# A change to a kernel

A Trainium2 kernel in raw Bass for eight cores. Each change is traced through the code before it is run; then its result is given, and at the end why.

## The inputs

From the reference program:

~~~python
kernel_name = 'mk_sandwich_d1_jaxref_1024_ee7b4f'
~~~

The reference program's inputs, by name, type and shape, before any split over the cores:

~~~text
L0_attn_x: float32 [8, 2048, 1024]
L0_attn_wq: float32 [1024, 1024]
L0_attn_wk: float32 [1024, 1024]
L0_attn_wv: float32 [1024, 1024]
L0_attn_wgq: float32 [1024, 512]
L0_attn_wgk: float32 [1024, 512]
L0_attn_wgv: float32 [1024, 512]
L0_attn_r_out_w: float32 [512, 1024]
L0_attn_gate_local_w: float32 [16, 64]
L0_attn_gate_remote_w: float32 [16, 64]
L0_attn_w_out: float32 [1024, 1024]
L0_ffn_packed_weight: int32 [262144]
L0_ffn_weight_scale: float32 [1]
L0_ffn_bias: float32 [1024]
~~~

## The kernel

This version passes the check below. Parts that the changes do not touch are left out, as marked.

~~~python
import contextlib
import numpy as np
import concourse.bass as bass
import concourse.mybir as mybir
from concourse.bass_utils import run_bass_kernel_spmd
from concourse.alu_op_type import AluOpType as OP
F32 = mybir.dt.float32
BF16 = mybir.dt.bfloat16
I32 = mybir.dt.int32
AF = mybir.ActivationFunctionType
AX = mybir.AxisListType.X
S = 2048
D = 1024
NT = 16
ND = 4
NSLOT = NT * ND
NEG = -1.0e30
MAGIC = 12582912.0
NUNIT = 24
def projection(i):
    return i if i < 8 else i + 4
class Count:
    def __init__(self, sem):
        self.sem = sem
        self.n = 0
    def inc(self, instr):
        self.n += 1
        instr.then_inc(self.sem, 1)
        return self.n
def build_program():
    nc = bass.Bass("TRN2", target_bir_lowering=False, detect_race_conditions=False)
    def hbm_in(name, shape, dt=F32):
        return nc.dram_tensor(name, shape, dt, kind="ExternalInput").ap()
# ... lines 34 to 51 left out
    y_h = nc.dram_tensor("y", [S, D], F32, kind="ExternalOutput").ap()
    def scratch(name, shape):
        return nc.dram_tensor(name, shape, F32, kind="Internal").ap()
# ... lines 55 to 61 left out
    sb = lambda name, shape, dt=F32: es.enter_context(nc.sbuf_tensor(name, shape, dt))
    sem = lambda name: es.enter_context(nc.semaphore(name))
    def generation(*tensors):
        with contextlib.ExitStack() as g:
            return [g.enter_context(nc.sbuf_tensor(*t)) for t in tensors]
    def region(name, size, *generations):
        out = [generation(*g) for g in generations]
        sb(name, [128, size])
        return out
    with es:
        ident = sb("identt", [128, 128])
# ... lines 73 to 80 left out
        col = lambda i, n=1: sm[:, i:i + n]
# ... lines 82 to 94 left out
        h_sum, (tern, Gp), (_, yo0, yo1, y1c, kT) = region(
            "RS", 8192,
            [(f"S{i}", [128, 4, 512], F32) for i in range(1, 5)],
            [("tern", [128, 8, 1024], BF16), ("Gp", [128, 4, 1024], F32)],
            [("ternk", [128, 4096], F32)] + [(f"yo{i}", [128, D], F32) for i in range(2)]
            + [("yone2", [128, D], F32), ("kT", [128, 8, 128], BF16)])
        yo = (yo0, yo1)
# ... lines 102 to 110 left out
        ao, y1 = ao_y1[0:2], (*ao_y1[2:4], y1c)
# ... lines 112 to 132 left out
        xs, mix, remg, z = (xs0, xs1), (mx0, mx1), (rm0, rm1), (z0, z1)
# ... lines 134 to 138 left out
        ppS = es.enter_context(nc.psum_tensor("ppS", [128, 4, 512], F32))
        psum = [ppS[:, i] for i in range(4)]
        psum += [es.enter_context(nc.psum_tensor(f"pp{i}", [128, 512], F32))[:] for i in range(4, 8)]
        c_st = 0
        c_mv = 48
        c_rs = 56
        c_nb = 60
        c_mx, c_sum = 64, 72
        c_l, c_r, c_nm = 80, 96, 112
        c_d, c_s, c_amax, c_t, c_fsc = 120, 121, 122, 123, 124
        ws_col, eps = col(126), col(127)
        low = col(88)
        unmagic = col(89)
        c_nb2 = 104
        d_id, d_small, d_gw = sem("d_id"), sem("d_small"), sem("d_gw")
        d_x = [sem(f"d_x{i}") for i in range(4)]
        d_wl = [sem(f"d_wl{i}") for i in range(2)]
        d_wr = [sem(f"d_wr{i}") for i in range(2)]
        d_vB = [sem(f"d_vB{i}") for i in range(4)]
        d_wg, d_wm, d_pk = sem("d_wg"), sem("d_wm"), sem("d_pk")
        d_gp = sem("d_gp")
        d_st = [sem(f"d_st{i}") for i in range(4)]
        d_gr = [sem(f"d_gr{i}") for i in range(2)]
# ... lines 162 to 168 left out
        d_y = [sem(f"d_y{i}") for i in range(2)]
# ... lines 170 to 173 left out
        p_sc, p_pt, p_pv, p_w = sem("p_sc"), sem("p_pt"), sem("p_pv"), sem("p_w")
        p_kT, p_f = sem("p_kT"), sem("p_f")
# ... lines 176 to 179 left out
        a_exp, a_pt, a_ao, a_rs2 = sem("a_exp"), sem("a_pt"), sem("a_ao"), sem("a_rs2")
        a_rs3, a_kT, a_rs4, a_n4 = sem("a_rs3"), sem("a_kT"), sem("a_rs4"), sem("a_n4")
        v_st1 = sem("v_st1")
        v_step, v_var1, v_h, v_pool, v_wg = (sem("v_step"), sem("v_var1"), sem("v_h"),
                                             sem("v_pool"), sem("v_wg"))
        v_eps, v_zero, v_wgc = sem("v_eps"), sem("v_zero"), sem("v_wgc")
        v_c11, v_c22, v_c12, v_s1, v_s3 = (sem("v_c11"), sem("v_c22"), sem("v_c12"), sem("v_s1"),
                                           sem("v_s3"))
        v_ls, v_lp, v_gr, v_rm = sem("v_ls"), sem("v_lp"), sem("v_gr"), sem("v_rm")
        v_nm, v_p2, v_r, v_mix = sem("v_nm"), sem("v_p2"), sem("v_r"), sem("v_mix")
        v_var2, v_y1, v_var3, v_k = sem("v_var2"), sem("v_y1"), sem("v_var3"), sem("v_k")
        v_z, v_var4, v_nb4 = sem("v_z"), sem("v_var4"), sem("v_nb4")
        g_sc, g_vd, g_y = sem("g_sc"), sem("g_vd"), sem("g_y")
        g_t, g_tv, g_s2, g_s4 = sem("g_t"), sem("g_tv"), sem("g_s2"), sem("g_s4")
        g_pk, g_tern, v_pk = sem("g_pk"), sem("g_tern"), sem("v_pk")
        def width(bk):
            return 64 * (bk + 1)
        def off(bk):
            return 32 if bk < 7 else 0
        def chunks(bk):
            return [min(128, width(bk) - 128 * c) for c in range((bk + 2) // 2)]
        def sync_program(E):
            def load_x(t):
                if t >= 4:
                    E.wait_ge(v_h, t - 3)
                E.dma_start(out=x_ring[t % 4][:], in_=x_h[128 * t:128 * (t + 1), :]
                            ).then_inc(d_x[t % 4], 16)
# ... lines 207 to 218 left out
            def load_vB(n, t):
                E.dma_start(out=t[:], in_=wv_h[n]).then_inc(d_vB[n], 16)
            load_x(0)
            E.dma_start(out=ident[:], in_=ident_h).then_inc(d_id, 16)
            load_w(0, 0)
            load_x(1)
# ... lines 225 to 271 left out
            def load_pk(i):
                if i:
                    E.wait_ge(v_pk, 4 * i)
                E.dma_start(out=pk0[:], in_=packed_h[:, 2 * i:2 * i + 2]).then_inc(d_pk, 16)
# ... lines 276 to 285 left out
            def load_k(T):
                E.dma_start(out=k_ring[T % 4][:], in_=k_d[T]).then_inc(d_k[T % 4], 16)
            def load_v(T):
                E.dma_start(out=v_ring[T % 4][:], in_=v_d[T]).then_inc(d_v[T % 4], 16)
            def load_q(T):
                E.dma_start(out=q_ring[T % 2][:], in_=q_d[T]).then_inc(d_q[T % 2], 16)
            def load_rem(T):
                E.dma_start(out=remg[T % 2][:], in_=rem_d[T]).then_inc(d_rm[T % 2], 16)
            def load_xs(T):
                E.dma_start(out=xs[T % 2][:], in_=x_h[128 * T:128 * (T + 1), :]
                            ).then_inc(d_xs[T % 2], 16)
            def store_rem(bk):
                for mp in range(4):
                    n = 4 * bk + mp
                    E.wait_ge(v_rm, n + 1)
                    E.dma_start(out=rem_d[2 * bk:2 * bk + 2, :, 256 * mp:256 * (mp + 1)
                                          ].rearrange("t p n -> p t n"),
                                in_=rst[n % 2][:]).then_inc(d_rs[n % 2], 16)
# ... lines 304 to 346 left out
            def store_y(f):
                E.wait_ge(g_y, f + 1)
                E.dma_start(out=y_h[128 * f:128 * (f + 1), :], in_=yo[f % 2][:]
                            ).then_inc(d_y[f % 2], 16)
            for T in range(2, NT):
                E.wait_ge(p_sc, 4 * ND * (T - 1))
                if T >= 3:
                    load_k(T)
                load_q(T)
                if T >= 3:
                    E.wait_ge(p_pv, ND * (T - 1))
                    if T >= 4:
                        E.wait_ge(g_vd, T - 3)
                    load_v(T)
                E.wait_ge(v_mix, 2 * (T - 1))
                load_rem(T)
                if T >= 3:
                    E.wait_ge(v_y1, T - 2)
                    load_xs(T - 1)
                if T >= 6:
                    store_y(T - 6)
            for f in range(NT - 6, NT):
                if f == NT - 6:
                    E.wait_ge(v_y1, NT - 2)
                    load_xs(NT - 1)
                store_y(f)
            for i in range(2):
                E.wait_ge(d_y[i], 16 * 8)
        def tensor_program(E):
            def transpose_h(t):
                E.wait_ge(v_h, t + 1)
                if t:
                    E.wait_ge(a_hT, 2 * t)
                for half in range(2):
                    for r in range(4):
                        c = 4 * half + r
                        i = E.matmul(psum[6 + half][:, 128 * r:128 * (r + 1)],
                                     h_tm[t % 2][:, 128 * c:128 * (c + 1)], ident[:],
                                     is_transpose=True, start=True, stop=True)
                    i.then_inc(p_hT, 1)
            def factors(u, p):
                P, r = divmod(u, 12)
                block = lambda tb, kh: hfm[:, 2 * P + tb, 4 * kh:4 * kh + 4]
                a = {1: block(0, 0), 2: block(0, 1), 3: h_sum[3], 4: block(1, 1), 5: h_sum[0], 6: h_sum[1],
                     7: h_sum[2]}[p]
                if r >= 8:
                    return a, {1: vB11, 2: vB21, 3: vB22, 4: v_sum[3], 5: v_sum[0], 6: v_sum[1],
                               7: v_sum[2]}[p]
                raw, total = w_raw[r % 2], w_sum[r % 2]
                return a, {1: raw[:, 0], 2: raw[:, 1], 3: raw[:, 3], 4: total[:, 3],
                           5: total[:, 0], 6: total[:, 1], 7: total[:, 2]}[p]
            def wait_weights(u, p):
# ... lines 399 to 412 left out
                else:
                    E.wait_ge(g_t, 4 * i + {5: 1, 6: 2, 7: 3, 4: 4}[p])
            def product(u, p, bank, start, done):
                wait_weights(u, p)
                a, b = factors(u, p)
# ... lines 418 to 428 left out
            def piece(u, p, bank, j, done):
                a, b = factors(u, p)
                cols = slice(128 * j, 128 * (j + 1))
                for k in range(4):
                    i = E.matmul(bank[:, cols], b[:, k], a[:, k, cols], start=(j == 0 and k == 0),
                                 stop=(j == 3 and k == 3), skip_group_check=True)
                if j == 3:
                    i.then_inc(done, 1)
            def bank_x(u):
                return psum[u % 2]
            def bank_y(u):
                return psum[2 + u % 2]
            def bank_z(u):
                return psum[3 if u == 1 else 4]
            def product_4(u):
                E.wait_ge(a_u3, u + 1)
                product(u, 4, bank_x(u), False, p_4)
            def product_3(u):
                E.wait_ge(v_c22, u + 1)
                product(u, 3, bank_y(u), False, p_3)
# ... lines 449 to 485 left out
            def latents():
                E.wait_ge(d_wg, 32)
                E.wait_ge(v_pool, 16)
                E.wait_ge(a_hT, 32)
                for bank, w in ((6, wgk_s), (7, wgv_s)):
                    for c in range(4):
                        for k in range(8):
                            i = E.matmul(psum[bank][:, 64 * c:64 * c + 64],
                                         w[:, k, 128 * c:128 * (c + 1)], pooled[:, k],
                                         start=(k == 0), stop=(k == 7))
                    i.then_inc(p_gkv, 1)
            def fold():
                E.wait_ge(d_wm, 32)
                E.wait_ge(a_gkv, 4)
                for ib in range(8):
                    if ib >= 2:
                        E.wait_ge(a_m, ib - 1)
                    for c in range(4):
                        i = E.matmul(psum[4 + ib % 2][:, 128 * c:128 * (c + 1)],
                                     wgqT_s[:, c, 128 * ib:128 * (ib + 1)], gkbd[:, c],
                                     start=True, stop=True)
                    i.then_inc(p_m, 1)
            def folded_values(c):
                for half in range(2):
                    n = 2 * c + half
                    if n == 0:
                        E.wait_ge(a_c21, NUNIT)
                        E.wait_ge(v_c12, NUNIT)
                    if n >= 3:
                        E.wait_ge(a_gp, n - 2)
                    E.matmul(psum[n % 3], gvbd[:, c], rout_s[:, c, 512 * half:512 * (half + 1)],
                             start=True, stop=True).then_inc(p_gp, 1)
# ... lines 518 to 606 left out
            def transpose_p(d, pair):
                t = d // ND
                E.wait_ge(g_sc, 2 * d + pair + 1)
                if d or pair:
                    E.wait_ge(a_pt, 2 * d + pair)
                else:
                    E.wait_ge(v_ls, NT)
                for hi in range(2):
                    for s in range(0 if t else 1, 2):
                        i = E.matmul(psum[4][:, 256 * hi + 128 * s:256 * hi + 128 * (s + 1)],
                                     Pb[d % 2][:, 2 * pair + hi, 128 * s:128 * (s + 1)], ident[:],
                                     is_transpose=True, start=True, stop=True)
                i.then_inc(p_pt, 1)
            def values(d):
                t, q = divmod(d, ND)
                E.wait_ge(a_pt, 2 * d + 2)
                if q == 0:
                    E.wait_ge(d_v[t % 4], 16 * (t // 4 + 1))
                    if t >= 2:
                        E.wait_ge(g_vd, t - 1)
                if d == 0:
                    E.wait_ge(a_lpT, NT)
                elif d % 2 == 0:
                    E.wait_ge(v_mix, d // 2)
                for pair in range(2):
                    p = 2 * q + pair
                    if t >= 2:
                        E.wait_ge(v_p2, 2 * (d - 2 * ND) + pair + 1)
                    for term in range(max(0, 1 - t), 3 if t >= 2 else 2):
                        for hi in range(2):
                            v = (v_ring[(t - 1) % 4], v_ring[(t - 2 if t >= 2 else t) % 4],
                                 v_diff[t % 2])[term]
                            probs = P2[pair][:, hi] if term == 2 else PT[pair][:, hi, term]
                            i = E.matmul(psum[5][64 * hi:64 * hi + 64,
                                                 128 * (p % 4):128 * (p % 4) + 128],
                                         v[:, 128 * p + 64 * hi:128 * p + 64 * hi + 64], probs,
                                         start=(term == max(0, 1 - t)),
                                         stop=(term == (2 if t >= 2 else 1)),
                                         tile_position=(0, 64 * hi))
                i.then_inc(p_pv, 1)
            def out_proj(w, half, *ks):
                for k in ks:
                    if k == 0:
                        E.wait_ge(v_mix, 2 * w + 1)
                        if w or half:
                            E.wait_ge(a_ao, 2 * w + half)
                        else:
                            E.wait_ge(d_wo, 32)
                            E.wait_ge(v_rm, 32)
                    if k == 4:
                        E.wait_ge(v_mix, 2 * w + 2)
                    wo = (wo_b if k >= 4 else wo_a)[:, k % 4, 512 * half:512 * (half + 1)]
                    i = E.matmul(psum[6], mix[w % 2][:, k], wo, start=(k == 0), stop=(k == 7))
                    if k == 7:
                        i.then_inc(p_w, 1)
            def transpose_k(e, half):
                if half:
                    E.wait_ge(a_kT, 2 * e + 1)
                else:
                    E.wait_ge(v_k, e + 1)
                    if e:
                        E.wait_ge(v_z, 2 * e)
                for r in range(4):
                    c = 4 * half + r
                    i = E.matmul(psum[7][:, 128 * r:128 * (r + 1)], u[:, 128 * c:128 * (c + 1)],
                                 ident[:], is_transpose=True, start=True, stop=True)
                i.then_inc(p_kT, 1)
            def ffn(f, half):
                E.wait_ge(a_kT, 2 * f + 2)
                if half:
                    E.wait_ge(v_z, 2 * f + 1)
                if f == 0 and half == 0:
                    E.wait_ge(g_tern, 16)
                for ic in range(8):
                    i = E.matmul(psum[7], kT[:, ic], tern[:, ic, 512 * half:512 * (half + 1)],
                                 start=(ic == 0), stop=(ic == 7))
                i.then_inc(p_f, 1)
            for d in range(ND * (NT + 3)):
                t, q = divmod(d, ND)
                w, e, f = t - 1, t - 2, t - 3
                dense, first, second = 0 <= w < NT, 0 <= e < NT, 0 <= f
                if d < NSLOT:
                    scores(d)
                lo = 4 * (q % 2)
                if dense:
                    out_proj(w, q // 2, lo)
                if 1 <= d <= NSLOT:
# ... lines 694 to 703 left out
                    out_proj(w, q // 2, lo + 3)
                if second and q == 0:
                    transpose_k(f, 1)
                if second and q in (1, 2):
                    ffn(f, q - 1)
                if first and q == 3:
                    transpose_k(e, 0)
                if 1 <= d <= NSLOT:
                    values(d - 1)
        def vector_program(E):
            step = Count(v_step)
            def chained(instr):
                E.wait_ge(v_step, step.inc(instr))
            def bn(c, src, half):
                return E.bn_stats(sm[:, c_st + 12 * c + 6 * half:c_st + 12 * c + 6 * half + 6],
                                  src[:, 512 * half:512 * (half + 1)])
            def aggregate(c):
                return E.bn_aggr(col(c_mv + 2 * c, 2), sm[:, c_st + 12 * c:c_st + 12 * c + 12])
            E.memset(eps, 1.0e-5).then_inc(v_eps, 1)
# ... lines 723 to 726 left out
            def statistics(t):
                xr = x_ring[t % 4]
                E.wait_ge(d_x[t % 4], 16 * (t // 4 + 1))
                if t:
                    E.wait_ge(v_var1, t)
                bn(0, xr, 0)
                bn(0, xr, 1).then_inc(v_st1, 1)
            def variance(t):
                E.wait_ge(v_st1, t + 1)
                if t:
                    E.wait_ge(a_rs1, t)
                aggregate(0).then_inc(v_var1, 1)
            def normalise(t):
                E.wait_ge(a_rs1, t + 1)
                chained(E.scalar_tensor_tensor(col(c_nb), col(c_mv), -1.0, col(c_rs), OP.mult,
                                               OP.mult))
                if t >= 2:
                    E.wait_ge(p_hT, 2 * (t - 1))
                E.tensor_scalar(h_tm[t % 2][:], x_ring[t % 4][:], col(c_rs), col(c_nb), OP.mult,
                                OP.add).then_inc(v_h, 1)
            def ln1(t):
                statistics(t)
                variance(t)
                normalise(t)
            def pool(t):
                E.wait_ge(a_hT, 2 * t + 2)
                j = t % 4
                E.reduce_sum(pooled[:, :, 4 * t:4 * t + 4],
                             hfm[:, t // 4, :, 128 * j:128 * (j + 1)].rearrange(
                                 "p k (s q) -> p k s q", q=32), axis=AX).then_inc(v_pool, 1)
# ... lines 757 to 790 left out
            def scale(u):
                return 0.125 if u % 12 < 4 else 1.0
            def block_11(u):
                E.wait_ge(p_2, u + 1)
                E.wait_ge(a_u1, u + 1)
                if u:
                    E.wait_ge(d_st[0], 16 * u)
                E.scalar_tensor_tensor(stage[0][:], psum[3 if u == 1 else 4], scale(u), U1[:],
                                       OP.mult, OP.add).then_inc(v_c11, 1)
            def block_22(u):
                E.wait_ge(p_5, u + 1)
                E.wait_ge(a_u3, u + 1)
                if u:
                    E.wait_ge(d_st[2], 16 * u)
                E.scalar_tensor_tensor(stage[2][:], psum[2 + u % 2], scale(u), U3[:],
                                       OP.mult, OP.add).then_inc(v_c22, 1)
            def block_12(u):
                E.wait_ge(p_3, u + 1)
                E.wait_ge(a_u2, u + 1)
                if u:
                    E.wait_ge(d_st[3], 16 * u)
                E.scalar_tensor_tensor(stage[3][:], psum[2 + u % 2], scale(u), U2[:],
                                       OP.mult, OP.add).then_inc(v_c12, 1)
# ... lines 814 to 845 left out
            def unpack(n):
                i, pos = divmod(n, 4)
                E.wait_ge(d_pk, 16 * (i + 1))
                if n:
                    E.wait_ge(g_pk, n)
                E.tensor_scalar(pk_t[:], pk0[:], 2 * pos, 3, OP.logical_shift_right, OP.bitwise_and
                                ).then_inc(v_pk, 1)
# ... lines 853 to 888 left out
            def gate_remote(bk, mp):
                n = 4 * bk + mp
                E.wait_ge(p_r, n + 1)
                if mp == 0:
                    E.wait_ge(d_grb[bk % 2], 32 * (bk // 2 + 1))
                if n >= 2:
                    E.wait_ge(d_rs[n % 2], 16 * (n // 2))
                E.tensor_tensor(rst[n % 2][:],
                                psum[6 + n % 2].rearrange("p (t n) -> p t n", t=2),
                                grb[bk % 2][:, :, 256 * mp:256 * (mp + 1)], OP.mult
                                ).then_inc(v_rm, 1)
# ... lines 900 to 920 left out
            def factor(d):
                t, q = divmod(d, ND)
                c = c_r + 4 * (d % 2)
                E.wait_ge(a_exp, 4 * d + 4)
                if d >= 2:
                    E.wait_ge(g_sc, 2 * d - 2)
                chained(E.reciprocal(col(c, 4), col(c_l + 4 * (d % 2), 4)))
                E.tensor_tensor(col(c, 4), col(c, 4), gl_s[:, t, 4 * q:4 * q + 4], OP.mult
                                ).then_inc(v_r, 1)
            def newest(d, pair):
                E.wait_ge(a_pt, 2 * d + pair + 1)
                E.wait_ge(p_pv, d)
                E.tensor_tensor(P2[pair][:], PT[pair][:, :, 1],
                                bass.AP(lower, 0, [[128, 128], [0, 2], [1, 128]]), OP.mult
                                ).then_inc(v_p2, 1)
            def mix_half(J):
                t, half = divmod(J, 2)
                E.wait_ge(p_pv, 2 * J + 2)
                if half == 0:
                    E.wait_ge(d_rm[t % 2], 16 * (t // 2 + 1))
                if t >= 2:
                    E.wait_ge(p_w, 2 * (t - 1))
                E.tensor_tensor(mix[t % 2][:, 4 * half:4 * half + 4].rearrange("p m n -> p (m n)"),
                                psum[5], remg[t % 2][:, 512 * half:512 * (half + 1)], OP.add
                                ).then_inc(v_mix, 1)
            def residual(e):
                E.wait_ge(a_rs2, e + 1)
                E.scalar_tensor_tensor(col(c_nb2 + e % 3), col(c_mv + 2), -1.0, col(c_rs + 1),
                                       OP.mult, OP.mult)
                if e >= 3:
                    E.wait_ge(g_y, e - 2)
                E.wait_ge(d_xs[e % 2], 16 * (e // 2 + 1))
                E.scalar_tensor_tensor(y1[e % 3][:], ao[e % 2][:], col(c_rs + 1), xs[e % 2][:],
                                       OP.mult, OP.add).then_inc(v_y1, 1)
            def centre(e):
                E.wait_ge(v_var3, e + 1)
                if e:
                    E.wait_ge(p_kT, 2 * e)
                chained(E.tensor_scalar(u[:], y1[e % 3][:], col(c_mv + 4), None, OP.subtract))
            def quantize(e):
                chained(E.reduce_max(col(c_amax), u[:], axis=AX, apply_absolute_value=True))
                E.wait_ge(a_rs3, e + 1)
                chained(E.tensor_scalar(col(c_d), col(c_amax), col(c_rs + 2), 1.0e-5, OP.mult,
                                        OP.max))
                chained(E.reciprocal(col(c_s), col(c_d)))
                chained(E.tensor_scalar(col(c_s), col(c_s), col(c_rs + 2), 127.0, OP.mult, OP.mult))
                E.tensor_scalar(u[:], u[:], col(c_s), MAGIC, OP.mult, OP.add).then_inc(v_k, 1)
                E.tensor_scalar(col(c_fsc + e % 2), col(c_d), ws_col, None, OP.mult)
            def ffn_out(f, half):
                hs = slice(512 * half, 512 * (half + 1))
                E.wait_ge(p_f, 2 * f + half + 1)
                if f >= 2:
                    E.wait_ge(a_n4, f - 1)
                E.scalar_tensor_tensor(z[f % 2][:, hs], psum[7], col(c_fsc + f % 2),
                                       bias_bc[:, hs], OP.mult, OP.add).then_inc(v_z, 1)
            for d in range(ND * (NT + 4)):
                t, q = divmod(d, ND)
                w, e, f, g = t - 1, t - 2, t - 3, t - 4
                dense, first, second, third = 0 <= w < NT, 0 <= e < NT, 0 <= f < NT, 0 <= g < NT
                if d % 2 and 3 <= d <= NSLOT + 1:
                    mix_half((d - 3) // 2)
                if d < NSLOT:
                    shift(d, 0)
                    shift(d, 1)
                if q == 0 and first:
                    E.wait_ge(a_ao, 2 * e + 2)
                    chained(bn(1, ao[e % 2], 1))
                    aggregate(1).then_inc(v_var2, 1)
                if q == 1 and third:
                    E.wait_ge(a_rs4, g + 1)
                    chained(E.scalar_tensor_tensor(col(c_t), col(c_mv + 6), -1.0, col(c_rs + 3),
                                                   OP.mult, OP.mult))
                    E.tensor_tensor(col(c_nb + 3), col(c_t), col(c_nb2 + g % 3), OP.add
                                    ).then_inc(v_nb4, 1)
                if q == 1 and first:
                    E.wait_ge(v_y1, e + 1)
                    bn(2, y1[e % 3], 0)
                if q == 2 and second:
                    ffn_out(f, 0)
                if q == 3 and second:
                    ffn_out(f, 1)
                if 2 * ND < d <= NSLOT:
                    newest(d - 1, 0)
# ... lines 1004 to 1009 left out
                if q == 1 and first:
                    chained(bn(2, y1[e % 3], 1))
                    aggregate(2).then_inc(v_var3, 1)
                    centre(e)
                if q == 2 and first:
                    quantize(e)
                if q == 3 and second:
                    E.wait_ge(v_z, 2 * f + 2)
                    bn(3, z[f % 2], 0)
                    chained(bn(3, z[f % 2], 1))
                    aggregate(3).then_inc(v_var4, 1)
                if q == 3 and dense:
                    E.wait_ge(a_ao, 2 * w + 1)
                    bn(1, ao[w % 2], 0)
                if d in (1, 2):
                    unpack(13 + d)
                if t == 0:
                    gate_remote(6 + q // 2, 2 * (q % 2))
                    gate_remote(6 + q // 2, 2 * (q % 2) + 1)
        def scalar_program(E):
            lns = Count(a_ln)
            def rsqrt(c, done):
                E.wait_ge(a_ln, lns.inc(E.activation(col(c_rs + c), col(c_mv + 2 * c + 1), AF.Ln,
                                                     bias=eps)))
                E.activation(col(c_rs + c), col(c_rs + c), AF.Exp, scale=-0.5).then_inc(done, 1)
            def rs1(t):
                E.wait_ge(v_var1, t + 1)
                if t:
                    E.wait_ge(v_h, t)
                rsqrt(0, a_rs1)
            def hT_out(t):
                for half in range(2):
                    E.wait_ge(p_hT, 2 * t + half + 1)
                    E.copy(hfm[:, t // 4, 4 * half:4 * half + 4, 128 * (t % 4):128 * (t % 4) + 128],
                           psum[6 + half][:].rearrange("p (k n) -> p k n", n=128)
                           ).then_inc(a_hT, 1)
            def scale(u):
                return 0.125 if u % 12 < 4 else 1.0
            def partial(u, out, done, taken, freed):
                E.wait_ge(done, u + 1)
                if u:
                    E.wait_ge(freed, u)
                E.activation(out[:], psum[u % 2], AF.Copy, scale=scale(u)).then_inc(taken, 1)
            def block_21(u):
                E.wait_ge(p_4, u + 1)
                if u:
                    E.wait_ge(d_st[1], 16 * u)
                E.activation(stage[1][:], psum[u % 2], AF.Copy, scale=scale(u)).then_inc(a_c21, 1)
            def store(u, n, done):
                P, r = divmod(u, 12)
                rows, half = int(n in (1, 2)), int(n in (2, 3))
                E.wait_ge(done, u + 1)
                if r >= 8:
                    out = v_d[8 * P + 4 * rows + r - 8, :, 512 * half:512 * (half + 1)]
# ... lines 1064 to 1103 left out
            def latents_out():
                E.wait_ge(v_zero, 1)
                for j, dst in ((0, gkbd), (1, gvbd)):
                    E.wait_ge(p_gkv, j + 1)
                    for hp in range(2):
                        rows = slice(64 * hp, 64 * hp + 64)
                        E.activation(dst[rows, :, 64 * hp:64 * hp + 64],
                                     psum[6 + j][rows, 0:256].rearrange("p (c n) -> p c n", n=64),
                                     AF.Copy, scale=1.0 / 32.0).then_inc(a_gkv, 1)
            def fold_out():
                for ib in range(8):
                    E.wait_ge(p_m, ib + 1)
                    E.copy(MW[:, ib, 32:544].rearrange("p (n h) -> p h n", h=8),
                           psum[4 + ib % 2][:].rearrange("p (h n) -> p h n", n=64)
                           ).then_inc(a_m, 1)
            def folded_values_out(c):
                for half in range(2):
                    n = 2 * c + half
                    E.wait_ge(p_gp, n + 1)
                    E.wait_ge(d_st[n % 4], 16 * (NUNIT + n // 4))
                    E.copy(stage[n % 4][:], psum[n % 3]).then_inc(a_gp, 1)
                    E.wait_ge(a_gp, n + 1)
                    E.dma_start(out=g_d[2 * c:2 * c + 2, :, 512 * half:512 * (half + 1)
                                        ].rearrange("h n o -> (h n) o"), in_=stage[n % 4][:]
                                ).then_inc(d_st[n % 4], 16)
# ... lines 1129 to 1134 left out
            def latent_exp(t):
                w = width(t // 2)
                E.wait_ge(v_ls, t + 1)
                E.activation(gtmp[:], gtmp[:], AF.Exp, scale=-1.0).then_inc(a_le, 1)
                E.activation(lp[t % 2][:, 0:w], lp[t % 2][:, 0:w], AF.Exp, scale=0.125
                             ).then_inc(a_le, 1)
            def latents_T_out(t):
# ... lines 1142 to 1156 left out
                if bk >= 2:
                    E.wait_ge(d_gr[bk % 2], 16 * (bk // 2))
                E.copy(grT[bk % 2][:, b], psum[3][0:16, 0:128]).then_inc(a_grT, 1)
            for t in range(NT):
                latent_exp(t)
# ... lines 1162 to 1166 left out
            def exps(d, pair):
                n = 256 if d >= ND else 128
                for hi in range(2):
                    j = 2 * pair + hi
                    E.wait_ge(v_nm, 2 * d + pair + 1)
                    if d >= 2:
                        E.wait_ge(p_pt, 2 * d - 2)
                    E.activation(Pb[d % 2][:, j, 256 - n:256], ppS[:, j, 384 - n:384],
                                 AF.Exp, bias=col(c_nm + 4 * (d % 2) + j),
                                 accum_out=col(c_l + 4 * (d % 2) + j)).then_inc(a_exp, 1)
            def p_out(d, pair):
                E.wait_ge(p_pt, 2 * d + pair + 1)
                if d:
                    E.wait_ge(p_pv, d)
                src = psum[4].rearrange("p (h s n) -> p h s n", s=2, n=128)
                if d >= ND:
                    E.copy(PT[pair][:], src).then_inc(a_pt, 1)
                else:
                    E.copy(PT[pair][:, :, 1], src[:, :, 1]).then_inc(a_pt, 1)
            def attn_out(w, half):
                E.wait_ge(p_w, 2 * w + half + 1)
                if w >= 2:
                    E.wait_ge(v_y1, w - 1)
                E.copy(ao[w % 2][:, 512 * half:512 * (half + 1)], psum[6]).then_inc(a_ao, 1)
            def kT_out(e, half):
                E.wait_ge(p_kT, 2 * e + half + 1)
                if e:
                    E.wait_ge(p_f, 2 * e)
                E.activation(kT[:, 4 * half:4 * half + 4],
                             psum[7].rearrange("p (c n) -> p c n", n=128), AF.Identity,
                             bias=unmagic).then_inc(a_kT, 1)
            for d in range(ND * (NT + 4)):
                t, q = divmod(d, ND)
                w, e, f, g = t - 1, t - 2, t - 3, t - 4
                dense, first, second, third = 0 <= w < NT, 0 <= e < NT, 0 <= f < NT, 0 <= g < NT
                if d < NSLOT:
                    exps(d, 0)
                if 1 <= d <= NSLOT:
                    p_out(d - 1, 0)
                if d < NSLOT:
                    exps(d, 1)
                if 1 <= d <= NSLOT:
                    p_out(d - 1, 1)
                if q == 0 and first:
                    E.wait_ge(v_var2, e + 1)
                    rsqrt(1, a_rs2)
                if q == 0 and third:
                    E.wait_ge(v_var4, g + 1)
                    if g:
                        E.wait_ge(a_n4, g)
                    rsqrt(3, a_rs4)
                if q == 0 and second:
                    kT_out(f, 1)
                if q == 1 and dense:
                    attn_out(w, 0)
                if q == 1 and third:
                    E.wait_ge(v_nb4, g + 1)
                    if g >= 2:
                        E.wait_ge(d_y[g % 2], 16 * (g // 2))
                    E.activation(yo[g % 2][:], z[g % 2][:], AF.Identity, scale=col(c_rs + 3),
                                 bias=col(c_nb + 3)).then_inc(a_n4, 1)
                if q == 2 and first:
                    E.wait_ge(v_var3, e + 1)
                    rsqrt(2, a_rs3)
                if q == 3 and dense:
                    attn_out(w, 1)
                if q == 3 and first:
                    kT_out(e, 0)
        def gpsimd_program(E):
            def weight_sums(i):
                slot = i % 2
                b11, b21, b12, b22 = [w_raw[slot][:, c] for c in range(4)]
                t1, t2, t3, t4 = [w_sum[slot][:, c] for c in range(4)]
                E.wait_ge(d_wl[slot], 16 * (i // 2 + 1))
                E.wait_ge(d_wr[slot], 16 * (i // 2 + 1))
                if i >= 2:
                    E.wait_ge(p_3, projection(i - 2) + 1)
                E.tensor_tensor(t1, b12, b11, OP.subtract).then_inc(g_t, 1)
                E.wait_ge(g_t, 4 * i + 1)
                E.tensor_tensor(t2, b22, t1, OP.subtract).then_inc(g_t, 1)
                E.tensor_tensor(t3, b22, b12, OP.subtract).then_inc(g_t, 1)
                E.wait_ge(g_t, 4 * i + 3)
                E.tensor_tensor(t4, b21, t2, OP.subtract).then_inc(g_t, 1)
# ... lines 1250 to 1276 left out
            def unpack(n):
                i, pos = divmod(n, 4)
                out = tern[:, 2 * i:2 * i + 2, 256 * pos:256 * (pos + 1)]
                E.wait_ge(v_pk, n + 1)
                if n == 0:
                    E.wait_ge(p_3, NUNIT)
                E.tensor_copy(out, pk_t[:]).then_inc(g_pk, 1)
                E.wait_ge(g_pk, n + 1)
                E.tensor_scalar(out, out, 1.0, None, OP.subtract).then_inc(g_tern, 1)
# ... lines 1286 to 1289 left out
                weight_sums(i)
            value_weight_sums()
            weight_sums(8)
            weight_sums(9)
            sums(1)
            for i in range(10, 16):
                weight_sums(i)
            for n in range(14):
                unpack(n)
            for d in range(ND * (NT + 4)):
                t, q = divmod(d, ND)
                n = 256 if t else 128
                if d < NSLOT:
                    E.wait_ge(v_r, d + 1)
                    for j in range(4):
                        i = E.tensor_scalar(Pb[d % 2][:, j, 256 - n:256], Pb[d % 2][:, j, 256 - n:256],
                                            col(c_r + 4 * (d % 2) + j), None, OP.mult)
                        if j % 2:
                            i.then_inc(g_sc, 1)
                if d in (1, 2):
                    unpack(13 + d)
                T, g = t + 1, t - 4
                if q == 3 and 2 <= T < NT:
                    E.wait_ge(d_v[T % 4], 16 * (T // 4 + 1))
                    if T >= 4:
                        E.wait_ge(p_pv, ND * (T - 1))
                    E.tensor_tensor(v_diff[T % 2][:], v_ring[T % 4][:], v_ring[(T - 2) % 4][:],
                                    OP.subtract).then_inc(g_vd, 1)
                if q == 1 and 0 <= g:
                    E.wait_ge(a_n4, g + 1)
                    E.tensor_tensor(yo[g % 2][:], yo[g % 2][:], y1[g % 3][:], OP.add
                                    ).then_inc(g_y, 1)
        with nc.Block() as block:
            @block.tensor
            def _(E):
                tensor_program(E)
            @block.vector
            def _(E):
                vector_program(E)
            @block.scalar
            def _(E):
                scalar_program(E)
            @block.gpsimd
            def _(E):
                gpsimd_program(E)
            @block.sync
            def _(E):
                sync_program(E)
    return nc
def _host_constants():
    ident = np.eye(128, dtype=np.float32)
    r = np.arange(128)[:, None]
    upper = (np.arange(128)[None, :] > r).astype(np.int32)
    lower = (r <= np.arange(128)[None, :]).astype(np.float32)
    n = np.repeat(np.arange(8), 8)[None, :]
    even = np.where(n <= r // 32, 0.0, NEG)
    odd = np.where(n <= 4 + r // 32, 0.0, NEG)
    return ident, upper, lower, np.concatenate([even, odd], axis=1).astype(np.float32)
# ... lines 1348 to 1352 left out
    ident, upper, lower, lmask = _host_constants()
    def by_blocks(w):
        return np.ascontiguousarray(f32(w).reshape(2, 4, 128, 2, 4, 128).transpose(4, 2, 3, 0, 1, 5)
                                    ).reshape(4, 128, 4, 512)
    def by_row(w):
        k = w.shape[0] // 128
        return np.ascontiguousarray(f32(w).reshape(k, 128, w.shape[1]).transpose(1, 0, 2))
# ... lines 1360 to 1375 left out
        ident=ident, upper=upper, lowerT=lower, lmask=lmask,
# ... lines 1377 to 1383 left out
~~~

## The check

Each version is built for the chip and then run in the instruction-level simulator with its race detector on. The run must end, and the outputs must be finite and agree with the reference within bounds. A version can fail by a data race, a semaphore race, a deadlock, NaN or inf, wrong values, a read of memory that it has not written, or a refusal by the build. The simulator fills memory that was never written with NaN and refuses most reads of bytes that still belong to an earlier tile.

## Change 1, to the kernel above

~~~diff
--- before.py
+++ after.py
@@ -149,6 +149,7 @@
         ws_col, eps = col(126), col(127)
         low = col(88)
         unmagic = col(89)
+        f_bank = {(13, 0): 7, (13, 1): 1, (14, 0): 4, (14, 1): 5, (15, 0): 0, (15, 1): 1}
         c_nb2 = 104
         d_id, d_small, d_gw = sem("d_id"), sem("d_small"), sem("d_gw")
         d_x = [sem(f"d_x{i}") for i in range(4)]
@@ -188,6 +189,7 @@
         v_ls, v_lp, v_gr, v_rm = sem("v_ls"), sem("v_lp"), sem("v_gr"), sem("v_rm")
         v_nm, v_p2, v_r, v_mix = sem("v_nm"), sem("v_p2"), sem("v_r"), sem("v_mix")
         v_var2, v_y1, v_var3, v_k = sem("v_var2"), sem("v_y1"), sem("v_var3"), sem("v_k")
+        v_yl, a_yl = sem("v_yl"), sem("a_yl")
         v_z, v_var4, v_nb4 = sem("v_z"), sem("v_var4"), sem("v_nb4")
         g_sc, g_vd, g_y = sem("g_sc"), sem("g_vd"), sem("g_y")
         g_t, g_tv, g_s2, g_s4 = sem("g_t"), sem("g_tv"), sem("g_s2"), sem("g_s4")
@@ -365,13 +367,17 @@
                     load_xs(T - 1)
                 if T >= 6:
                     store_y(T - 6)
-            for f in range(NT - 6, NT):
-                if f == NT - 6:
-                    E.wait_ge(v_y1, NT - 2)
-                    load_xs(NT - 1)
+            E.wait_ge(v_y1, NT - 2)
+            load_xs(NT - 1)
+            for f in range(NT - 6, NT - 1):
                 store_y(f)
-            for i in range(2):
-                E.wait_ge(d_y[i], 16 * 8)
+            for half in range(2):
+                E.wait_ge(a_yl, half + 1)
+                E.dma_start(out=y_h[128 * (NT - 1):128 * NT, 512 * half:512 * (half + 1)],
+                            in_=yo[(NT - 1) % 2][:, 512 * half:512 * (half + 1)]
+                            ).then_inc(d_y[(NT - 1) % 2], 16)
+            E.wait_ge(d_y[0], 16 * 8)
+            E.wait_ge(d_y[1], 16 * 9)
         def tensor_program(E):
             def transpose_h(t):
                 E.wait_ge(v_h, t + 1)
@@ -681,7 +687,50 @@
                     i = E.matmul(psum[7], kT[:, ic], tern[:, ic, 512 * half:512 * (half + 1)],
                                  start=(ic == 0), stop=(ic == 7))
                 i.then_inc(p_f, 1)
-            for d in range(ND * (NT + 3)):
+            def ending():
+                L = NT - 1
+                out_proj(L, 0, 0, 1)
+                transpose_p(NSLOT - 1, 0)
+                out_proj(L, 0, 2, 3)
+                transpose_p(NSLOT - 1, 1)
+                transpose_k(L - 2, 1)
+                values(NSLOT - 1)
+                E.wait_ge(a_exp, 4 * NSLOT)
+                for k in range(4):
+                    E.matmul(psum[0], mix[L % 2][:, k], wo_a[:, k, 512:1024], start=(k == 0),
+                             stop=False)
+                out_proj(L, 0, 4, 5, 6, 7)
+                for k in range(4):
+                    i = E.matmul(psum[0], mix[L % 2][:, 4 + k], wo_b[:, k, 512:1024], start=False,
+                                 stop=(k == 3))
+                i.then_inc(p_w, 1)
+                for f in (L - 2, L - 1, L):
+                    if f > L - 2:
+                        E.wait_ge(v_k, f + 1)
+                        for half in range(2):
+                            if f == L and half == 0:
+                                E.wait_ge(a_ao, 2 * L + 1)
+                            elif f == L:
+                                E.wait_ge(v_z, 2 * (L - 2) + 1)
+                            for r in range(4):
+                                c = 4 * half + r
+                                i = E.matmul(psum[(2 if f < L else 6) + half][:, 128 * r:128 * (r + 1)],
+                                             u[:, 128 * c:128 * (c + 1)], ident[:],
+                                             is_transpose=True, start=True, stop=True)
+                            i.then_inc(p_kT, 1)
+                    for half in range(2):
+                        if f == L and half == 0:
+                            E.wait_ge(a_ao, 2 * L + 2)
+                        elif f == L:
+                            E.wait_ge(v_z, 2 * (L - 2) + 2)
+                        for ic in range(8):
+                            if half == 0 and ic % 4 == 0:
+                                E.wait_ge(a_kT, 2 * f + 1 + ic // 4)
+                            i = E.matmul(psum[f_bank[f, half]], kT[:, ic],
+                                         tern[:, ic, 512 * half:512 * (half + 1)],
+                                         start=(ic == 0), stop=(ic == 7))
+                        i.then_inc(p_f, 1)
+            for d in range(NSLOT):
                 t, q = divmod(d, ND)
                 w, e, f = t - 1, t - 2, t - 3
                 dense, first, second = 0 <= w < NT, 0 <= e < NT, 0 <= f
@@ -710,6 +759,7 @@
                     transpose_k(e, 0)
                 if 1 <= d <= NSLOT:
                     values(d - 1)
+            ending()
         def vector_program(E):
             step = Count(v_step)
             def chained(instr):
@@ -971,9 +1021,65 @@
                 E.wait_ge(p_f, 2 * f + half + 1)
                 if f >= 2:
                     E.wait_ge(a_n4, f - 1)
-                E.scalar_tensor_tensor(z[f % 2][:, hs], psum[7], col(c_fsc + f % 2),
+                E.scalar_tensor_tensor(z[f % 2][:, hs], psum[f_bank.get((f, half), 7)], col(c_fsc + f % 2),
                                        bias_bc[:, hs], OP.mult, OP.add).then_inc(v_z, 1)
-            for d in range(ND * (NT + 4)):
+            def shift_of_z(g):
+                E.wait_ge(a_rs4, g + 1)
+                chained(E.scalar_tensor_tensor(col(c_t), col(c_mv + 6), -1.0, col(c_rs + 3),
+                                               OP.mult, OP.mult))
+                E.tensor_tensor(col(c_nb + 3), col(c_t), col(c_nb2 + g % 3), OP.add
+                                ).then_inc(v_nb4, 1)
+            def last_stats(c, rows, done):
+                bn(c, rows, 0)
+                chained(bn(c, rows, 1))
+                aggregate(c).then_inc(done, 1)
+            def ending():
+                L = NT - 1
+                E.wait_ge(a_ao, 2 * L)
+                chained(bn(1, ao[(L - 1) % 2], 1))
+                aggregate(1).then_inc(v_var2, 1)
+                shift_of_z(L - 3)
+                residual(L - 1)
+                newest(NSLOT - 1, 0)
+                newest(NSLOT - 1, 1)
+                E.wait_ge(v_y1, L)
+                last_stats(2, y1[(L - 1) % 3], v_var3)
+                mix_half(2 * L + 1)
+                centre(L - 1)
+                quantize(L - 1)
+                ffn_out(L - 2, 0)
+                E.wait_ge(a_ao, 2 * L + 1)
+                bn(1, ao[L % 2], 0)
+                ffn_out(L - 2, 1)
+                E.wait_ge(a_ao, 2 * L + 2)
+                chained(bn(1, ao[L % 2], 1))
+                aggregate(1).then_inc(v_var2, 1)
+                E.wait_ge(v_z, 2 * L - 2)
+                last_stats(3, z[(L - 2) % 2], v_var4)
+                residual(L)
+                E.wait_ge(v_y1, L + 1)
+                last_stats(2, y1[L % 3], v_var3)
+                shift_of_z(L - 2)
+                centre(L)
+                quantize(L)
+                ffn_out(L - 1, 0)
+                ffn_out(L - 1, 1)
+                E.wait_ge(v_z, 2 * L)
+                last_stats(3, z[(L - 1) % 2], v_var4)
+                shift_of_z(L - 1)
+                for half in range(2):
+                    ffn_out(L, half)
+                    E.wait_ge(v_z, 2 * L + half + 1)
+                    i = bn(3, z[L % 2], half)
+                chained(i)
+                aggregate(3).then_inc(v_var4, 1)
+                shift_of_z(L)
+                E.wait_ge(d_y[L % 2], 16 * (L // 2))
+                for half in range(2):
+                    hs = slice(512 * half, 512 * (half + 1))
+                    E.scalar_tensor_tensor(yo[L % 2][:, hs], z[L % 2][:, hs], col(c_rs + 3),
+                                           y1[L % 3][:, hs], OP.mult, OP.add).then_inc(v_yl, 1)
+            for d in range(NSLOT):
                 t, q = divmod(d, ND)
                 w, e, f, g = t - 1, t - 2, t - 3, t - 4
                 dense, first, second, third = 0 <= w < NT, 0 <= e < NT, 0 <= f < NT, 0 <= g < NT
@@ -987,11 +1093,7 @@
                     chained(bn(1, ao[e % 2], 1))
                     aggregate(1).then_inc(v_var2, 1)
                 if q == 1 and third:
-                    E.wait_ge(a_rs4, g + 1)
-                    chained(E.scalar_tensor_tensor(col(c_t), col(c_mv + 6), -1.0, col(c_rs + 3),
-                                                   OP.mult, OP.mult))
-                    E.tensor_tensor(col(c_nb + 3), col(c_t), col(c_nb2 + g % 3), OP.add
-                                    ).then_inc(v_nb4, 1)
+                    shift_of_z(g)
                 if q == 1 and first:
                     E.wait_ge(v_y1, e + 1)
                     bn(2, y1[e % 3], 0)
@@ -1026,6 +1128,7 @@
                 if t == 0:
                     gate_remote(6 + q // 2, 2 * (q % 2))
                     gate_remote(6 + q // 2, 2 * (q % 2) + 1)
+            ending()
         def scalar_program(E):
             lns = Count(a_ln)
             def rsqrt(c, done):
@@ -1187,15 +1290,59 @@
                 E.wait_ge(p_w, 2 * w + half + 1)
                 if w >= 2:
                     E.wait_ge(v_y1, w - 1)
-                E.copy(ao[w % 2][:, 512 * half:512 * (half + 1)], psum[6]).then_inc(a_ao, 1)
+                E.copy(ao[w % 2][:, 512 * half:512 * (half + 1)],
+                       psum[0 if w == NT - 1 and half else 6]).then_inc(a_ao, 1)
             def kT_out(e, half):
                 E.wait_ge(p_kT, 2 * e + half + 1)
                 if e:
                     E.wait_ge(p_f, 2 * e)
                 E.activation(kT[:, 4 * half:4 * half + 4],
-                             psum[7].rearrange("p (c n) -> p c n", n=128), AF.Identity,
+                             psum[(2 if e == NT - 2 else 6) + half if e >= NT - 2 else 7].rearrange("p (c n) -> p c n", n=128), AF.Identity,
                              bias=unmagic).then_inc(a_kT, 1)
-            for d in range(ND * (NT + 4)):
+            def rs4(g):
+                E.wait_ge(v_var4, g + 1)
+                if g:
+                    E.wait_ge(a_n4, g)
+                rsqrt(3, a_rs4)
+            def normalised(g):
+                E.wait_ge(v_nb4, g + 1)
+                if g >= 2:
+                    E.wait_ge(d_y[g % 2], 16 * (g // 2))
+                E.activation(yo[g % 2][:], z[g % 2][:], AF.Identity, scale=col(c_rs + 3),
+                             bias=col(c_nb + 3)).then_inc(a_n4, 1)
+            def ending():
+                L = NT - 1
+                rs4(L - 3)
+                E.wait_ge(v_var2, L)
+                rsqrt(1, a_rs2)
+                p_out(NSLOT - 1, 0)
+                normalised(L - 3)
+                p_out(NSLOT - 1, 1)
+                kT_out(L - 2, 1)
+                E.wait_ge(v_var3, L)
+                rsqrt(2, a_rs3)
+                attn_out(L, 0)
+                attn_out(L, 1)
+                E.wait_ge(v_var2, L + 1)
+                rsqrt(1, a_rs2)
+                kT_out(L - 1, 0)
+                kT_out(L - 1, 1)
+                rs4(L - 2)
+                normalised(L - 2)
+                E.wait_ge(v_var3, L + 1)
+                rsqrt(2, a_rs3)
+                kT_out(L, 0)
+                kT_out(L, 1)
+                rs4(L - 1)
+                normalised(L - 1)
+                rs4(L)
+                E.wait_ge(v_nb4, NT)
+                for half in range(2):
+                    hs = slice(512 * half, 512 * (half + 1))
+                    E.wait_ge(v_yl, half + 1)
+                    E.activation(yo[L % 2][:, hs], yo[L % 2][:, hs], AF.Identity,
+                                 bias=col(c_nb + 3)).then_inc(a_yl, 1)
+            for d in range(NSLOT):
                 t, q = divmod(d, ND)
                 w, e, f, g = t - 1, t - 2, t - 3, t - 4
                 dense, first, second, third = 0 <= w < NT, 0 <= e < NT, 0 <= f < NT, 0 <= g < NT
@@ -1211,20 +1358,13 @@
                     E.wait_ge(v_var2, e + 1)
                     rsqrt(1, a_rs2)
                 if q == 0 and third:
-                    E.wait_ge(v_var4, g + 1)
-                    if g:
-                        E.wait_ge(a_n4, g)
-                    rsqrt(3, a_rs4)
+                    rs4(g)
                 if q == 0 and second:
                     kT_out(f, 1)
                 if q == 1 and dense:
                     attn_out(w, 0)
                 if q == 1 and third:
-                    E.wait_ge(v_nb4, g + 1)
-                    if g >= 2:
-                        E.wait_ge(d_y[g % 2], 16 * (g // 2))
-                    E.activation(yo[g % 2][:], z[g % 2][:], AF.Identity, scale=col(c_rs + 3),
-                                 bias=col(c_nb + 3)).then_inc(a_n4, 1)
+                    normalised(g)
                 if q == 2 and first:
                     E.wait_ge(v_var3, e + 1)
                     rsqrt(2, a_rs3)
@@ -1232,6 +1372,7 @@
                     attn_out(w, 1)
                 if q == 3 and first:
                     kT_out(e, 0)
+            ending()
         def gpsimd_program(E):
             def weight_sums(i):
                 slot = i % 2
@@ -1296,7 +1437,11 @@
                 weight_sums(i)
             for n in range(14):
                 unpack(n)
-            for d in range(ND * (NT + 4)):
+            def add_rows(g):
+                E.wait_ge(a_n4, g + 1)
+                E.tensor_tensor(yo[g % 2][:], yo[g % 2][:], y1[g % 3][:], OP.add
+                                ).then_inc(g_y, 1)
+            for d in range(NSLOT):
                 t, q = divmod(d, ND)
                 n = 256 if t else 128
                 if d < NSLOT:
@@ -1316,9 +1461,9 @@
                     E.tensor_tensor(v_diff[T % 2][:], v_ring[T % 4][:], v_ring[(T - 2) % 4][:],
                                     OP.subtract).then_inc(g_vd, 1)
                 if q == 1 and 0 <= g:
-                    E.wait_ge(a_n4, g + 1)
-                    E.tensor_tensor(yo[g % 2][:], yo[g % 2][:], y1[g % 3][:], OP.add
-                                    ).then_inc(g_y, 1)
+                    add_rows(g)
+            for g in range(NT - 4, NT - 1):
+                add_rows(g)
         with nc.Block() as block:
             @block.tensor
             def _(E):
~~~

### Trace

1. Hunks in diff order.
- `f_bank`: PSUM banks for `ffn` of f = 13, 14, 15.
- `v_yl`, `a_yl`: new semaphores.
- Sync tail: `load_xs(15)`, `store_y(10..14)`, then two half stores of row tile 15 on `d_y[1]`, with final waits 128 and 144.
- Tensor: loop cut to `range(NSLOT)`; `ending()` adds `out_proj` into banks 6 and 0, transposes into banks 7, 2, 3 and 6, 7, and `ffn` through `f_bank`.
- Vector: `ffn_out` reads `f_bank`; `shift_of_z`, `last_stats` and `ending()` are added.
- Scalar: banks change in `attn_out` and `kT_out`; `rs4`, `normalised` and `ending()` are added.
- GpSimd: `add_rows`, loop cut, tail g = 12..14.

2. State at the loop cut, d = 63 (t=15, q=3). Vector has emitted `mix_half(30)`, so `v_mix` reaches 31; the tail calls `mix_half(31)`. Tensor has emitted `transpose_k(13, 0)` (e=13), and Scalar `kT_out(13, 0)`. The `a_kT` count is then 14 first halves plus 13 second halves = 27. `newest` ran for d = 8..62, and the tail adds 63, so `v_p2` ends at 112; `values(63)` waits for 111 and 112. These counts agree.

3. `out_proj(15, 0, 0, 1)` waits `v_mix` 31 and `a_ao` 30. Does the second half in bank 0 overrun the score banks? `E.wait_ge(a_exp, 4 * NSLOT)` is 256, which is every exponential, and it stands before the first write of `psum[0]`. Groups in banks 6 and 0 are open together, but in different banks, so one `start` cannot clear the other's bits. `p_w` reaches 31 from `out_proj` and then 32; `attn_out(15, 0)` reads bank 6 and `attn_out(15, 1)` bank 0, matching those counts.

4. The end of f = 13 on Tensor. `transpose_k(L - 2, 1)` waits `a_kT` 27 and writes all 512 columns of `psum[7]`, bringing `p_kT` to 28. Scalar's `kT_out(13, 1)` waits `p_kT` 28. Its bank expression gives 7, since e = 13 is below `NT - 2` = 14. It reads all of bank 7 and its `then_inc(a_kT, 1)` makes 28.

The `ffn` for f = 13, half 0, follows: `if half == 0 and ic % 4 == 0: E.wait_ge(a_kT, 2 * f + 1 + ic // 4)`. At ic = 0 this is 27; at ic = 4 it is 28. The destination is `psum[f_bank[13, 0]]`, which is bank 7.

So the matmuls ic = 0..3 write bank 7, the first with `start=True`, while the only `a_kT` value required is 27. That is the count of `kT_out(13, 0)`, already met before the transpose. The read by `kT_out(13, 1)` is the 28th increment, required only at ic = 4. The removed `ffn` waited `a_kT` 2f+2 = 28 before its first matmul.

5. Does another wait order that read before the write? Tensor's waits between `transpose_k(13, 1)` and the `ffn`:
- `values(63)`: `a_pt` 128, from `p_out(63, 1)`, which Scalar issues before `kT_out(13, 1)`. `d_v` and `g_vd` come from the value loads and differences. `v_p2` 112 comes from `newest(63, 1)`, which waits `a_pt` 128 and `p_pv` 63.
- `a_exp` 256: earlier Scalar work.
- `out_proj(L, 0, 4, ...)`: `v_mix` 32. Vector's tail before `mix_half(31)` waits `a_ao` 30, `a_rs4` 13, `a_rs2` 15, then `g_y` 12, `d_xs`, `a_pt`, `v_y1` 15, and in `mix_half` `p_pv` 64 and `p_w` 28. All the Scalar increments among them are issued before `kT_out(13, 1)`. `a_rs3` 15, issued after it, is waited for only in `quantize(14)`, after `mix_half(31)`.
- For f = 13 neither `a_ao` nor `v_z` is waited for, since those branches test `f == L`.

No path remains. Scalar's read of bank 7 and Tensor's write of bank 7 are unordered. By the Trainium skill's PSUM page, a TensorE write and a ScalarE access to the same bank and quadrant must be guarded by a semaphore; the hardware does not arbitrate. In time the read probably finishes during `values(63)` and the output projections, but only duration says so.

6. Remaining bank reuse. f = 13 half 1 uses bank 1, free after `a_exp` 256. f = 14 transposes into banks 2 and 3, also free, and `kT_out(14, half)` reads 2 + half. Here the split wait is harmless: `ffn` writes bank 4, not a transpose bank, and `a_pt` 128 has freed 4. Bank 5 is freed by `v_mix` 32. For f = 15, bank 6 waits `a_ao` 31, bank 7 waits `v_z` 27, bank 0 waits `a_ao` 32 and bank 1 waits `v_z` 28. Its transposes sit in 6 and 7 while its `ffn` uses 0 and 1. Only f = 13 reuses its transpose bank under the weaker wait.

7. Could a cycle stop the run earlier? Scalar's `kT_out(13, 1)` needs `p_kT` 28, issued before `values(63)`, whose `a_pt` 128 precedes it on Scalar. `rsqrt(2)` for 14 needs `v_var3` 15, which Vector emits before `mix_half(31)`. `centre(14)` waits `p_kT` 28. `residual(15)` waits `a_rs2` 16 and `g_y` 13; `add_rows(12)` follows `normalised(12)`. `shift_of_z(13)` waits `a_rs4` 14, which follows `kT_out(14, 1)`, and that needs `p_f` 28 and `p_kT` 30 without this Vector step. `quantize(15)` waits `a_rs3` 16, which follows `normalised(13)` and thus `shift_of_z(13)`, emitted earlier. No cycle appears.

8. The last row tile. `d_y[1]` gets 7 full stores (f = 1, 3, ..., 13) and two halves: 9 × 16 = 144, as waited. Vector waits `d_y[1]` 112 before rewriting `yo[1]`. The first `scalar_tensor_tensor` computes z·rs + y1; Scalar adds `col(c_nb + 3)` after `v_yl` and `v_nb4` 16; the store waits `a_yl`. `rs4(15)` waits `a_n4` 15, so `col(c_nb + 3)` is not overwritten under `normalised(14)`. This closes.

9. Weighing. Counts, last-tile arithmetic and progress hold on the printed lines. The one fault is the missing order on bank 7 at f = 13, half 0: the write needs `a_kT` 27 where the reader signals 28. The order is missing on every schedule, so the race detector should report it before the output comparison. Forecast: a data race between `kT_out(13, 1)` and the first `ffn` matmuls of f = 13.

Verdict before the run: it fails with a data race (chance of passing: 5 in 100).

### Result

The version failed with a data race.

~~~text
PsumBankConflict: PSUM bank conflict (core 0): PE WRITE(pp7) and the earlier Activation READ(pp7) both use PSUM bank 7, partitions 0-31, and nothing orders them: the earlier instruction is Activation instruction #894 and engine PE is only synchronized with Activation instructions through #893.
Prior Instruction I-10767 : ACT Activation out=[dt.bfloat16@kT_set+512:[[1024, 128], [1, 512]]] in=[dt.float32@pp7_set:[[512, 128], [1, 512]], dt.float32@small_set+89:[[128, 128], [1, 1]], 1, 0] func=ActivationFunctionType.Identity  update:S[a_kT]++1
Current Instruction I-5238 :  PE Matmult out=[dt.float32@pp7_set:[[512, 128], [1, 512]]] in=[dt.bfloat16@tern_set:[[8192, 128], [1, 512]], dt.bfloat16@kT_set:[[1024, 128], [1, 128]]] start_tensor_calc=True stop_tensor_calc=False tile_size=(128, 128) tile_position=(0, 0) 
~~~

## Trying a fix

Steps 4 and 5 of the trace found this fault. Activation #894 is `kT_out(13, 1)`, which reads `pp7` with bias `small_set+89` (`unmagic`) and writes `kT_set+512`. PE's Matmult is `ffn` f = 13, half 0, whose wait at ic = 0 admits it at 27, before that read's increment to 28.

~~~diff
--- before.py
+++ after.py
@@ -726,5 +726,5 @@
                         for ic in range(8):
                             if half == 0 and ic % 4 == 0:
-                                E.wait_ge(a_kT, 2 * f + 1 + ic // 4)
+                                E.wait_ge(a_kT, 2 * f + (2 if f == L - 2 else 1 + ic // 4))
                             i = E.matmul(psum[f_bank[f, half]], kT[:, ic],
                                          tern[:, ic, 512 * half:512 * (half + 1)],
~~~

For f = 13 both waits become `a_kT` 28, so PE's first write of bank 7 follows Scalar's read. `kT_out(13, 1)` needs `p_kT` 28 and `p_f` 26, both issued earlier by PE, so no cycle arises. Tiles 14 and 15 keep the split wait, since their `ffn` banks 4, 5, 0 and 1 differ from their transpose banks. No count changes. The recounted tail shows no second fault; left-out lines remain the risk. Chance of passing: 90 in 100.

The patched version passed the check.

The run confirms that PE's first write of bank 7 now follows Scalar's read and that the tail completes with the right outputs; the patched version was not run on a chip. The patch cures the fault. It gives up only the early start of four matmuls at f = 13, half 0, which write the bank still being read. Tiles 14 and 15 keep the split wait, and the printed tail shows no other place to mend.

## Why change 1 failed

The Trainium skill's PSUM page decides the case: a TensorE write and a ScalarE access to one bank and quadrant need a semaphore between them, and the hardware does not arbitrate. Before the change, `E.wait_ge(a_kT, 2 * f + 2)` at the head of `ffn` supplied that order. A chip would be exposed if the two accesses overlapped; whether they would was not run.

The trace in hindsight. The forecast was right. Steps 4 and 5 decided it.

Step 5 is false where it lists `d_v` and `g_vd` among the waits of `values(63)`: both stand under `if q == 0:`, and q is 3 at d = 63, so neither is waited for there. Its conclusion does not depend on them, since a wait that is absent orders nothing.

The patched version shows that the rest of the tail (steps 6 to 8) builds and runs in the simulator; a chip was not run.

To carry over. When a wait for a whole copy out of PSUM is split so that matmuls start after its first half, check whether the matmuls write the bank that the second half's copy still reads, separately for each iteration whose bank table differs.
